# A change to a kernel

A Trainium2 kernel in raw Bass. Each change is traced through the code before it is run; then its result is given, and at the end why.

## The kernel

This version passes the check below. Parts that the changes do not touch are left out, as marked.

~~~python
import concourse.bass as bass
from concourse import mybir
from contextlib import ExitStack
F32 = mybir.dt.float32
BF16 = mybir.dt.bfloat16
I32 = mybir.dt.int32
U32 = mybir.dt.uint32
ALU = mybir.AluOpType
ACT = mybir.ActivationFunctionType
AX = mybir.AxisListType
B, S, D = 4, 256, 512
H, KVH, HD = 32, 8, 16
GROUP = H // KVH
E, TOP = 32, 2
P = 128
KT = D // P
QTS = S // P
T = B * QTS
KV = KVH * HD
QKV = D + 2 * KV
EPS = 1e-5
NMOD = 6
ORDER = [0, 2, 4, 6, 1, 3, 5, 7]
STEPS = T * KVH
SPLITS = [(0, 0), (1, 0), (0, 1)]
CAP = P
PRIM = E * CAP
OVB = (B * S * TOP - 1) // CAP
SLOTS = PRIM + OVB * CAP
BIG = 65536.0
RING = 8
KEPT = 4
C_ID, C_MASK, C_TRI, C_IOTA, C_BASE, C_THR, C_J, C_ROPE = 0, 128, 256, 384, 416, 448, 456, 472
C_END = C_ROPE + QTS * 2 * HD
def unit(n, h):
    t, i = divmod(n, KVH)
    return (t // 2) * 3 * KVH + (i if t % 2 == 0 else KVH + 2 * i + h)
WHEN = {"ln1": -19, "xh": -18.2, "hT": -16.9, "qkv": -16, "bias": -14.9, "rope": -13.9, "split": -12.9, "rest": -11.9,
# ... lines 39 to 41 left out
LEAD = 8.9
LAG = 2.2
def schedule():
    jobs = [(-18, "mods", 0), (-6.5, "mods", 1)]
    for t in range(T):
        jobs += [(KVH * t + at, name[:5] if name[:5] == "stack" else name, 5 * t + int(name[5]) if name[:5] == "stack" else t)
                 for name, at in WHEN.items()]
    jobs += [(n, "probs", n) for n in range(STEPS)]
    jobs += [(n - LEAD, "peak", n) for n in range(STEPS)]
    jobs += [(4 * i + 3 + LAG, "pv", i) for i in range(STEPS // 4)]
    return [(name, i) for _, name, i in sorted(jobs)]
def bank_uses(jobs):
    uses, n = {}, 0
    fills = {"hT": ["hT"], "qkv": ["q", "kv"], "stack": ["stack"], "peaks": ["peaks"], "wo": ["wo"], "h2T": ["h2T"], "route": ["gate"], "place": ["rank"]}
    for job, i in jobs:
        for name in ["mcol"] if (job, i) == ("mods", 0) else fills.get(job, []):
            uses[(name, i)] = n
            n += 1
    return uses, n
def program(nc, x, cT, wmod, wqkv, bqkv, wo, bo, gate, ew, eb, const, out):
    JOBS = schedule()
    USES, NUSES = bank_uses(JOBS)
    ctx = ExitStack()
    with ctx:
        def sb(name, shape, dt=F32):
            return ctx.enter_context(nc.sbuf_tensor(name, shape, dt))
        def sem(name):
            return ctx.enter_context(nc.semaphore(name))
        modrow = nc.dram_tensor("modrow", (5, B, D), F32, kind="Internal").ap()
        xs = nc.dram_tensor("xs", (SLOTS, D), F32, kind="Internal").ap()
        ys = nc.dram_tensor("ys", (SLOTS, D), F32, kind="Internal").ap()
        hs = nc.dram_tensor("hs", (T * P, D), F32, kind="Internal").ap()
        ring = sb("ring", [P, RING, KT * D])
        xt = sb("xt", [P, T, D])
        wqkv_sb = sb("wqkv_sb", [P, KT, QKV])
        wo_sb = sb("wo_sb", [P, GROUP, D])
        gate_sb = sb("gate_sb", [P, KT, E])
        bqkv_bc = sb("bqkv_bc", [P, QKV])
        eb_sb = sb("eb_sb", [E, D])
        cst = sb("cst", [P, C_END])
        identB = sb("identB", [P, P], BF16)
        maskB = sb("maskB", [P, P], BF16)
# ... lines 84 to 89 left out
        bc = sb("bc", [P, 2, 4, D])
# ... lines 91 to 95 left out
        xh = sb("xh", [P, 2, D])
        hT = sb("hT", [P, 2, KT, P])
        qk = sb("qk", [P, D + KV])
        ra = sb("ra", [P, D + KV])
        rb = sb("rb", [P, D + KV])
# ... lines 101 to 108 left out
        npart = sb("npart", [P, 3, H], BF16)
        nT = sb("nT", [96, 2, P], BF16)
        pick = sb("pick", [96, H], BF16)
        rbc = sb("rbc", [P, D])
        aT = sb("aT", [P, GROUP * P])
        xg = sb("xg", [P, D])
        t2 = sb("t2", [P, D])
# ... lines 116 to 125 left out
        cw = sb("cw", [P, TOP, T])
        oh = sb("oh", [P, TOP, T, E])
# ... lines 128 to 143 left out
        ejf = sb("ejf", [P, OVB + 1])
# ... lines 145 to 147 left out
        spare = wqkv_sb[:, :, :].rearrange("p k n -> p (k n)")
        ohd = spare[:, 0:TOP * T * E].rearrange("p (s t e) -> p s t e", s=TOP, t=T)
        nbm = spare[:, 512:768].rearrange("p (e m) -> p e m", e=E)
        ejm = spare[:, 768:1280].rearrange("p (j e) -> p j e", e=E)
        cm = spare[:, 1280:1536].rearrange("p (t e) -> p t e", t=T)
        cmT = spare[0:E, 1536:1792].rearrange("e (s q) -> e s q", s=2)
        xe = xh[:, :, :]
        xeT = hT[:, :, :, :].rearrange("p s k q -> p s (k q)")
        ye = bc[:, 1, 0:2, :]
        yg = [[rbc[:, :], aT[:, :]], [h2T[:, :], hm[:, :]], [ra[:, 0:D], rb[:, 0:D]], [qk[:, 0:D], t2[:, :]]]
        def bank(name):
            return ctx.enter_context(nc.psum_tensor(name, [P, 512], F32))
        SB = [bank(f"SB{i}") for i in range(2)]
        TB = [bank(f"TB{i}") for i in range(2)]
        OB = bank("OB")
        ZB = bank("ZB")
        GB = [bank(f"GB{i}") for i in range(2)]
# ... lines 165 to 170 left out
        ld_gate = sem("ld_gate")
        ld_w = [sem(f"ld_w{i}") for i in range(RING)]
        ld_bc = [sem(f"ld_bc{i}") for i in range(2)]
        ld_gb = sem("ld_gb")
# ... lines 175 to 223 left out
        dlt_done = sem("dlt_done")
        ex_done = sem("ex_done")
        ctl_done = sem("ctl_done")
        cm_done = sem("cm_done")
        cmT_full = sem("cmT_full")
        cmT_done = sem("cmT_done")
        eb_full = sem("eb_full")
        eb_done = sem("eb_done")
        ld_xe = [sem(f"ld_xe{i}") for i in range(2)]
        xT_full = sem("xT_full")
        xT_done = sem("xT_done")
        y_full = sem("y_full")
        y_done = sem("y_done")
        st_y = [sem(f"st_y{i}") for i in range(2)]
        ov_zero = sem("ov_zero")
        ov_h = sem("ov_h")
        ov_scat = sem("ov_scat")
        ov_w = sem("ov_w")
        ov_x = sem("ov_x")
# ... lines 243 to 245 left out
        ov_yd = sem("ov_yd")
        ov_st = sem("ov_st")
        gath = [sem(f"gath{i}") for i in range(4)]
        out_done = sem("out_done")
        st_out = sem("st_out")
        ident = cst[:, C_ID:C_ID + P]
        iota = cst[:, C_IOTA:C_IOTA + E]
        base = cst[:, C_BASE:C_BASE + E]
        rope = cst[:, C_ROPE:C_END].rearrange("p (q s d) -> p q s d", q=QTS, s=2)
        def full(eng, key):
            n = USES[key]
            eng.wait_ge(g_full[n % 2], n // 2 + 1)
            return GB[n % 2]
        def read_signal(key):
            name, i = key
            return {"mcol": (modc_done, 1), "hT": (hT_done, i + 1), "q": (qk_done, 2 * i + 1), "kv": (v_done, i + 1),
                    "stack": (stacked, i + 1), "peaks": (nT_done, i + 1),
                    "wo": (att_done, i + 1), "h2T": (h2T_done, i + 1), "gate": (lg_done, i + 1),
                    "rank": (rank_done, i + 1)}[name]
        KEYS = {n: key for key, n in USES.items()}
        def p_turned(n, k):
            c = n % 4
            at = (2 * (c % 2) + k) * 512
            return ring[:, KEPT + 2 * (n // 4 % 2) + c // 2, at:at + 512]
        block = ctx.enter_context(nc.Block())
        @block.sync
        def _(sp):
            def load_mod(m):
                sp.dma_start(ring[:, m, :], wmod[m]).then_inc(ld_w[m], 16)
            sp.dma_start(cT_sb[:, :], cT).then_inc(ld_c, 16)
            for i in range(2):
                sp.dma_start(xt[:, i, :], x[i * P:(i + 1) * P, :]).then_inc(ld_x[i], 16)
            sp.dma_start(cst[:, :], const).then_inc(ld_const, 16)
            for m in range(2):
                load_mod(m)
# ... lines 281 to 285 left out
            sp.wait_ge(ld_x[0], 16)
            sp.dma_start(xt[:, 2:T, :], x[2 * P:, :].rearrange("(t p) d -> p t d", p=P)).then_inc(ld_x[0], 16)
            sp.dma_start(wo_sb[:, :, :], wo).then_inc(ld_wo, 16)
            sp.dma_start(gate_sb[:, :, :], gate).then_inc(ld_gate, 16)
            sp.dma_start(eb_sb[:, :], eb).then_inc(ld_gate, 16)
            sp.wait_ge(mod_rows, 2)
            sp.dma_start(modrow[0], modA[64:64 + B, :]).then_inc(st_mod, 16)
            sp.dma_start(modrow[1], rowt[64:64 + B, 0, :]).then_inc(st_mod, 16)
# ... lines 294 to 297 left out
            for b in range(2):
                sp.dma_start(bc[:, b, :, :], modrow[0:4, b, :].partition_broadcast(P)).then_inc(ld_bc[b], 16)
            sp.wait_ge(mod_mm, 2)
            for e in range(KEPT):
                sp.dma_start(ring[:, e, :], ew[e]).then_inc(ld_w[e], 16)
            sp.wait_ge(pool_set, 5)
            for e in range(E):
                sp.dma_start(xs[e * CAP:(e + 1) * CAP, :].rearrange("p (w d) -> p w d", w=8), zero[:, :].unsqueeze(1).to_broadcast([P, 8, D // 8])).then_inc(st_zero, 16)
            for j in range(OVB):
                sp.dma_start(ys[PRIM + j * CAP:PRIM + (j + 1) * CAP, :].rearrange("p (w d) -> p w d", w=8),
                             zero[:, :].unsqueeze(1).to_broadcast([P, 8, D // 8])).then_inc(st_zero, 16)
            for t in range(T):
                sp.wait_ge(h2_done, t + 1)
                sp.dma_start(hs[t * P:(t + 1) * P, :], h2[:, t % 2, :]).then_inc(st_h[t % 2], 16)
                if t % 2 == 1 and t < T - 1:
                    b = t // 2 + 2
                    if b < B:
                        sp.dma_start(bc[:, b % 2, :, :], modrow[0:4, b, :].partition_broadcast(P)).then_inc(ld_bc[b % 2], 16)
                    elif b == B:
                        sp.dma_start(bc[:, 0, :, :], modrow[4].partition_broadcast(P)).then_inc(ld_gb, 16)
                if t == T - 2:
                    sp.wait_ge(pv_done, STEPS // 4)
                    for e in range(KEPT, RING):
                        sp.dma_start(ring[:, e, :], ew[e]).then_inc(ld_w[e], 16)
            for i in range(2):
                sp.wait_ge(scat[i], 16 * TOP * T // 2)
            for e in range(E):
                if e >= 2:
                    sp.wait_ge(xT_full, e - 1)
                sp.dma_start(xe[:, e % 2, :], xs[e * CAP:(e + 1) * CAP, :]).then_inc(ld_xe[e % 2], 16)
                if e >= 2 and e - 2 + RING < E:
                    sp.wait_ge(y_full, e - 1)
                    sp.dma_start(ring[:, (e - 2) % RING, :], ew[e - 2 + RING]).then_inc(ld_w[(e - 2) % RING], 16)
            sp.wait_ge(ctl_done, 1)
            more = sp.value_load(ctl[0:1, OVB:OVB + 1], min_val=0, max_val=OVB)
            with sp.If(more > 0):
                for j in range(OVB):
                    sp.dma_start(xs[PRIM + j * CAP:PRIM + (j + 1) * CAP, :].rearrange("p (w d) -> p w d", w=8), zero[:, :].unsqueeze(1).to_broadcast([P, 8, D // 8])).then_inc(ov_zero, 16)
                for i in range(2):
                    sp.wait_ge(st_h[i], 16 * T // 2)
                for t in range(T):
                    if t >= 1:
                        sp.wait_ge(ov_scat, 16 * TOP * t)
                    sp.dma_start(h2[:, 0, :], hs[t * P:(t + 1) * P, :]).then_inc(ov_h, 16)
                sp.wait_ge(ov_scat, 16 * TOP * T)
                sp.wait_ge(y_full, E)
                for j in range(OVB):
                    if j >= 1:
                        sp.wait_ge(ov_y, j)
                    of = sp.value_load(ctl[0:1, j:j + 1], min_val=0, max_val=E - 1)
                    sp.dma_start(ring[:, 0:1, :], ew[bass.ds(of, 1), :, :].rearrange("e p n -> p e n")).then_inc(ov_w, 16)
                    sp.dma_start(xe[:, 0, :], xs[PRIM + j * CAP:PRIM + (j + 1) * CAP, :]).then_inc(ov_x, 16)
            for t in range(T):
                sp.wait_ge(out_done, t + 1)
                sp.dma_start(out[t * P:(t + 1) * P, :], xt[:, t, :]).then_inc(st_out, 16)
            sp.wait_ge(st_out, 16 * T)
            for i in range(2):
                sp.wait_ge(st_h[i], 16 * T // 2)
        @block.tensor
        def _(pe):
            def fill(key):
                n = USES[key]
                if n >= 2:
                    signal, count = read_signal(KEYS[n - 2])
                    pe.wait_ge(signal, count)
                return GB[n % 2]
            def filled(ins, key):
                ins.then_inc(g_full[USES[key] % 2], 1)
            def modulation(ms):
                for m in ms:
                    pe.wait_ge(ld_w[m], 16)
                for k in range(KT):
                    for m in ms:
                        at = 32 * (m % 4)
                        mm = pe.matmul(TB[m // 4][at:at + 32, :],
                                       sil8[:, k, :, :].rearrange("p r b -> p (r b)"),
                                       ring[:, m, k * D:(k + 1) * D], start=(k == 0), stop=(k == KT - 1))
                mm.then_inc(mod_mm, 1)
            pe.wait_ge(ld_const, 16)
            pe.wait_ge(cast_done, 1)
            for job, i in JOBS:
# ... lines 379 to 492 left out
                elif job == "route":
                    bk = fill(("gate", i))
                    pe.wait_ge(h2T_done, i + 1)
                    if i == 0:
                        pe.wait_ge(ld_gate, 32)
                    for k in range(KT):
                        mm = pe.matmul(bk[:, 0:E], h2T[:, k * P:(k + 1) * P], gate_sb[:, k, :], start=(k == 0), stop=(k == KT - 1))
                    filled(mm, ("gate", i))
# ... lines 501 to 503 left out
                    pe.matmul(bk[:, 0:E], triB[:, :], cnt[:, i, :], start=True, stop=False)
                    mm = pe.matmul(bk[:, 0:E], onesB[:, :], cum[:, i, :], start=False, stop=True)
                    filled(mm, ("rank", i))
            def bias_rows(t):
                pe.wait_ge(cmT_done, t + 1)
                if t >= 2:
                    pe.wait_ge(eb_done, t - 1)
                pe.matmul(GB[t % 2][:, :], cmT[:, t % 2, :], eb_sb[:, :], start=True, stop=True).then_inc(eb_full, 1)
            pe.wait_ge(rank_done, T)
            pe.wait_ge(aT_done, T)
            pe.wait_ge(tot_ready, 1)
            pe.matmul(OB[:, 0:E], onesB[:, :], cum[:, T, :], start=True, stop=True).then_inc(tot_full, 1)
            pe.wait_ge(cm_done, 1)
            pe.wait_ge(exp_done, 3 * KVH * B)
            for t in range(T):
                if t >= 2:
                    pe.wait_ge(cmT_done, t - 1)
                pe.transpose(TB[t % 2][0:E, 0:P], cm[:, t, :], ident).then_inc(cmT_full, 1)
                if t >= 1:
                    bias_rows(t - 1)
            bias_rows(T - 1)
            for e in range(E + 1):
                if e < E:
                    pe.wait_ge(ld_xe[e % 2], 16 * (e // 2 + 1))
                    if e >= 2:
                        pe.wait_ge(xT_done, e - 1)
                    if e == 0:
                        pe.wait_ge(cmT_done, T)
                    for k in range(KT):
                        mm = pe.transpose(TB[e % 2][:, k * P:(k + 1) * P], xe[:, e % 2, k * P:(k + 1) * P], ident)
                    mm.then_inc(xT_full, 1)
                if e >= 1:
                    f = e - 1
# ... lines 537 to 539 left out
                    if f >= 2:
                        pe.wait_ge(y_done, f - 1)
                    if f == 0:
                        pe.wait_ge(eb_done, T)
                    for k in range(KT):
                        mm = pe.matmul(GB[f % 2][:, :], xeT[:, f % 2, k * P:(k + 1) * P], ring[:, r, k * D:(k + 1) * D],
                                       start=(k == 0), stop=(k == KT - 1))
                    mm.then_inc(y_full, 1)
            pe.wait_ge(ctl_done, 1)
            more = pe.value_load(ctl[0:1, OVB:OVB + 1], min_val=0, max_val=OVB)
            with pe.If(more > 0):
                pe.wait_ge(y_done, E)
                for j in range(OVB):
                    pe.wait_ge(ov_x, 16 * (j + 1))
                    for k in range(KT):
                        mm = pe.transpose(TB[0][:, k * P:(k + 1) * P], xe[:, 0, k * P:(k + 1) * P], ident)
                    mm.then_inc(ov_xT, 1)
                    pe.wait_ge(ov_w, 16 * (j + 1))
                    pe.wait_ge(ov_xTd, j + 1)
                    if j >= 1:
                        pe.wait_ge(ov_yd, j)
                    for k in range(KT):
                        mm = pe.matmul(GB[0][:, :], xeT[:, 0, k * P:(k + 1) * P], ring[:, 0, k * D:(k + 1) * D],
                                       start=(k == 0), stop=(k == KT - 1))
                    mm.then_inc(ov_y, 1)
        @block.scalar
        def _(act):
            act.wait_ge(ld_c, 16)
            act.activation(sil[:, 0, :], cT_sb[:, :], ACT.Exp, scale=-1.0).then_inc(silu_e, 1)
            for job, i in JOBS:
                if job == "hT":
# ... lines 571 to 575 left out
                    for k in range(KT):
                        ins = act.activation(hT[:, i % 2, k, :], bk[:, k * P:(k + 1) * P], ACT.Identity,
                                             bias=modcol[:, k, b:b + 1], scale=modcol[:, k, 32 + b:33 + b])
                    ins.then_inc(hT_done, 1)
                elif job == "split":
                    act.wait_ge(roped, i + 1)
                    if i >= 1:
                        full(act, ("stack", 5 * i - 1))
                    act.activation(qp[:, :, 2:4, :], rb[:, 0:D].rearrange("p (h o d) -> p h o d", o=1, d=HD).to_broadcast([P, H, 2, HD]),
                                   ACT.Copy)
                    act.activation(kp[:, :, 1, :], rb[:, D:D + KV].rearrange("p (h d) -> p h d", d=HD), ACT.Copy).then_inc(part1, 1)
                elif job == "rest":
                    act.wait_ge(rest1, i + 1)
# ... lines 589 to 591 left out
                elif job == "stack":
                    t, c = divmod(i, 5)
                    rows = full(act, (job, i))[0:96, :].bitcast(BF16)
                    if c < 4:
                        act.activation(qs[:, t % 3, 8 * c:8 * c + 8, :].rearrange("p h q -> p (h q)"), rows, ACT.Copy).then_inc(stacked, 1)
                    else:
                        act.activation(ks[:, t // 2 % 2, :, (t % 2) * P:(t % 2 + 1) * P],
                                       rows.rearrange("p (g q) -> p g q", g=KVH), ACT.Copy).then_inc(stacked, 1)
                elif job == "peaks":
                    bk = full(act, (job, i))
                    act.activation(nT[:, i % 2, :], bk[0:96, 0:P // 2].bitcast(BF16), ACT.Copy).then_inc(nT_done, 1)
                elif job == "probs":
                    for k in range(1 + i // KVH % 2):
                        u = unit(i, k)
                        act.wait_ge(t_full[u % 2], u // 2 + 1)
                        if i // 4 >= 2:
                            act.wait_ge(pv_done, i // 4 - 1)
                        act.activation(p_turned(i, k), TB[u % 2][:, :], ACT.Exp).then_inc(exp_done, 1)
                elif job == "h2T":
                    bk = full(act, ("h2T", i))
                    if i >= 1:
                        full(act, ("gate", i - 1))
                    act.activation(h2T[:, :], bk[:, :], ACT.Copy).then_inc(h2T_done, 1)
            act.wait_ge(dlt_done, 1)
            act.activation(ex[:, :], dlt[:, :], ACT.Exp).then_inc(ex_done, 1)
            for t in range(T):
                act.wait_ge(cmT_full, t + 1)
                if t >= 2:
                    act.wait_ge(eb_full, t - 1)
                act.activation(cmT[:, t % 2, :], TB[t % 2][0:E, 0:P], ACT.Copy).then_inc(cmT_done, 1)
            for e in range(E + 1):
                if e < E:
                    act.wait_ge(xT_full, e + 1)
                    if e >= 2:
                        act.wait_ge(y_full, e - 1)
                    act.activation(xeT[:, e % 2, :], TB[e % 2][:, :], ACT.Copy).then_inc(xT_done, 1)
                if e >= 1:
                    act.wait_ge(y_done, e)
                    act.dma_start(ys[(e - 1) * CAP:e * CAP, :], ye[:, (e - 1) % 2, :]).then_inc(st_y[(e - 1) % 2], 16)
            act.wait_ge(ctl_done, 1)
            more = act.value_load(ctl[0:1, OVB:OVB + 1], min_val=0, max_val=OVB)
            with act.If(more > 0):
                for j in range(OVB):
                    act.wait_ge(ov_xT, j + 1)
                    if j >= 1:
                        act.wait_ge(ov_y, j)
                    act.activation(xeT[:, 0, :], TB[0][:, :], ACT.Copy).then_inc(ov_xTd, 1)
                    act.wait_ge(ov_yd, j + 1)
                    act.dma_start(ys[PRIM + j * CAP:PRIM + (j + 1) * CAP, :], ye[:, 0, :]).then_inc(ov_st, 16)
        @block.gpsimd
        def _(pool):
            pool.memset(half[:, :], -0.5).then_inc(pool_set, 1)
# ... lines 644 to 653 left out
            for job, i in JOBS:
# ... lines 655 to 675 left out
                elif job == "wo":
                    if i % 2 == 0:
                        pool.wait_ge(ld_bc[i // 2 % 2], 16 * (i // 4 + 1))
                    if i >= 1:
                        pool.wait_ge(x2_done, i)
                    pool.tensor_tensor(xg[:, :], xt[:, i, :], bc[:, i // 2 % 2, 1, :], ALU.add).then_inc(xg_done, 1)
                elif job == "ln2":
                    pool.wait_ge(stats2, i + 1)
                    pool.tensor_tensor(rstd[:, 1, i, :], veps[:, 1, i, :], half[:, 0:1], ALU.pow).then_inc(rstd2, 1)
                elif job == "pos":
                    pool.wait_ge(pos_done, i + 1)
                    if i == 0:
                        pool.wait_ge(st_zero, 16 * (E + OVB))
                    for s in range(TOP):
                        pool.indirect_dma_start(out=xs[0:PRIM, :], in_=h2[:, i % 2, :], in_offset=None,
                                                out_offset=bass.IndirectOffsetOnAxis(ap=posi[:, s, i:i + 1], axis=0),
                                                bounds_check=PRIM - 1, oob_is_err=False).then_inc(scat[i % 2], 16)
            pool.wait_ge(ctl_done, 1)
            more = pool.value_load(ctl[0:1, OVB:OVB + 1], min_val=0, max_val=OVB)
            with pool.If(more > 0):
                pool.wait_ge(ov_zero, 16 * OVB)
                for t in range(T):
                    pool.wait_ge(ov_h, 16 * (t + 1))
                    for s in range(TOP):
                        pool.indirect_dma_start(out=xs, in_=h2[:, 0, :], in_offset=None,
                                                out_offset=bass.IndirectOffsetOnAxis(ap=ovi[:, s, t:t + 1], axis=0),
                                                bounds_check=SLOTS - 1, oob_is_err=False).then_inc(ov_scat, 16)
                pool.wait_ge(ov_st, 16 * OVB)
            for i in range(2):
                pool.wait_ge(st_y[i], 16 * E // 2)
            for t in range(T):
                if t >= 4:
                    pool.wait_ge(out_done, t - 3)
                for s in range(TOP):
                    pool.indirect_dma_start(out=yg[t % 4][s], out_offset=None, in_=ys,
                                            in_offset=bass.IndirectOffsetOnAxis(ap=posgi[:, s, t:t + 1], axis=0),
                                            bounds_check=SLOTS - 1, oob_is_err=False).then_inc(gath[t % 4], 16)
        @block.vector
        def _(dve):
            taken = [0]
            def step(ins):
                taken[0] += 1
                ins.then_inc(dve_step, 1)
                dve.wait_ge(dve_step, taken[0])
            def statistics(ln, i, done):
                step(dve.bn_stats(st6[:, ln, i, :], xt[:, i, :]))
                step(dve.bn_aggr(mv[:, ln, i, :], st6[:, ln, i, :]))
                dve.tensor_scalar(veps[:, ln, i, :], mv[:, ln, i, 1:2], EPS, None, ALU.add).then_inc(done, 1)
            def gate_rows(src, rows, out_rows):
                dve.tensor_scalar(rowt[rows, 1, :], src, 0.0, 2.0, ALU.is_ge, ALU.mult)
                step(dve.tensor_scalar(rowt[rows, 0, :], src, -1.0, 0.25, ALU.mult, ALU.max))
                step(dve.tensor_tensor(rowt[rows, 0, :], rowt[rows, 0, :], src, ALU.max))
                step(dve.scalar_tensor_tensor(out=out_rows, in0=rowt[rows, 1, :], scalar=-1.0, in1=rowt[rows, 0, :],
                                              op0=ALU.add, op1=ALU.mult))
# ... lines 730 to 740 left out
            for job, i in JOBS:
# ... lines 742 to 826 left out
                elif job == "norm":
                    step(dve.reciprocal(rbc[:, D // 2:D], ZB[:, D // 2:D]))
                    dve.wait_ge(rbc_done, i + 1)
                    if i >= 1:
                        full(dve, ("wo", i - 1))
                    dve.tensor_tensor(aT[:, :], OB[:, :], rbc[:, :], ALU.mult).then_inc(aT_done, 1)
                elif job == "x2":
                    if i % 2 == 0:
                        dve.wait_ge(ld_bc[i // 2 % 2], 16 * (i // 4 + 1))
                    bk = full(dve, ("wo", i))
                    dve.tensor_tensor(t2[:, :], bk[:, :], bc[:, i // 2 % 2, 0, :], ALU.mult).then_inc(att_done, 1)
                    dve.wait_ge(att_done, i + 1)
                    dve.wait_ge(xg_done, i + 1)
                    dve.tensor_tensor(xt[:, i, :], t2[:, :], xg[:, :], ALU.add).then_inc(x2_done, 1)
                elif job == "ln2":
                    dve.wait_ge(x2_done, i + 1)
# ... lines 843 to 845 left out
                elif job == "h2":
                    dve.wait_ge(rstd2, i + 1)
                    if i >= 2:
                        dve.wait_ge(scat[i % 2], 16 * TOP * (i // 2))
                        dve.wait_ge(st_h[i % 2], 16 * (i // 2))
                        full(dve, ("h2T", i - 2))
                    dve.scalar_tensor_tensor(out=h2[:, i % 2, :], in0=hm[:, :], scalar=rstd[:, 1, i, :],
                                             in1=bc[:, i // 2 % 2, 3, :], op0=ALU.mult, op1=ALU.add).then_inc(h2_done, 1)
                elif job == "choose":
                    bk = full(dve, ("gate", i))
                    dve.tensor_copy(lg[:, :], bk[:, 0:E]).then_inc(lg_done, 1)
                    dve.wait_ge(lg_done, i + 1)
# ... lines 858 to 862 left out
                    step(ins)
                    dve.tensor_tensor(cnt[:, i, :], oh[:, 0, i, :], oh[:, 1, i, :], ALU.add).then_inc(cnt_done, 1)
                    dve.wait_ge(cnt_done, i + 1)
                    ins = dve.tensor_tensor(cum[:, i + 1, :], cum[:, i, :], cnt[:, i, :], ALU.add)
                    if i == T - 1:
                        ins.then_inc(tot_ready, 1)
                    else:
                        step(ins)
                elif job == "pos":
                    bk = full(dve, ("rank", i))
                    dve.tensor_scalar(pa[:, 0, :], bk[:, 0:E], float(CAP), BIG, ALU.is_ge, ALU.mult)
                    dve.tensor_tensor(pa[:, 1, :], bk[:, 0:E], base, ALU.add).then_inc(rank_done, 1)
                    dve.wait_ge(rank_done, i + 1)
                    step(dve.tensor_tensor(pa[:, 0, :], pa[:, 0, :], pa[:, 1, :], ALU.add))
                    step(dve.tensor_tensor(pp[:, :, :], oh[:, :, i, :], pa[:, 0:1, :].to_broadcast([P, TOP, E]), ALU.mult))
                    step(dve.tensor_reduce(pos[:, :, i], pp[:, :, :], AX.X, ALU.add))
                    dve.tensor_copy(posi[:, :, i], pos[:, :, i]).then_inc(pos_done, 1)
            dve.tensor_tensor(dlt[:, :], top[:, :, 1], top[:, :, 0], ALU.subtract).then_inc(dlt_done, 1)
            dve.wait_ge(ex_done, 1)
            step(dve.tensor_scalar(e1[:, :], ex[:, :], 1.0, None, ALU.add))
            step(dve.reciprocal(cw[:, 0, :], e1[:, :]))
            step(dve.tensor_tensor(cw[:, 1, :], ex[:, :], cw[:, 0, :], ALU.mult))
            for s in range(TOP):
                ins = dve.tensor_tensor(ohd[:, s, :, :], oh[:, s, :, :], cw[:, s, :].unsqueeze(2).to_broadcast([P, T, E]), ALU.mult)
            step(ins)
            dve.tensor_tensor(cm[:, :, :], ohd[:, 0, :, :], ohd[:, 1, :, :], ALU.add).then_inc(cm_done, 1)
            dve.wait_ge(cm_done, 1)
            dve.wait_ge(tot_full, 1)
            step(dve.tensor_tensor(nbm[:, :, :], OB[:, 0:E].unsqueeze(2).to_broadcast([P, E, 8]),
                                   cst[:, C_THR:C_THR + 8].unsqueeze(1).to_broadcast([P, E, 8]), ALU.is_gt))
# ... lines 893 to 909 left out
                                   cst[:, C_J:C_J + OVB + 1].unsqueeze(2).to_broadcast([P, OVB + 1, E]), ALU.is_le))
            step(dve.tensor_reduce(ejf[:, :], ejm[:, :, :], AX.X, ALU.add))
            step(dve.tensor_copy(ejf[:, OVB:OVB + 1], inc[:, E - 1:E]))
            dve.tensor_scalar(ctl[:, :], ejf[:, :], float(E - 1), None, ALU.min).then_inc(ctl_done, 1)
            dve.wait_ge(ld_gb, 16)
            for t in range(T):
                dve.wait_ge(eb_full, t + 1)
                dve.tensor_tensor(t2[:, :], GB[t % 2][:, :], bc[:, 0, t // 2, :], ALU.mult).then_inc(eb_done, 1)
                dve.wait_ge(eb_done, t + 1)
                step(dve.tensor_tensor(xt[:, t, :], xt[:, t, :], t2[:, :], ALU.add))
            for e in range(E):
                dve.wait_ge(y_full, e + 1)
                if e >= 2:
                    dve.wait_ge(st_y[e % 2], 16 * (e // 2))
                dve.tensor_copy(ye[:, e % 2, :], GB[e % 2][:, :]).then_inc(y_done, 1)
            more = dve.value_load(ctl[0:1, OVB:OVB + 1], min_val=0, max_val=OVB)
            with dve.If(more > 0):
                for i in range(2):
                    dve.wait_ge(st_y[i], 16 * E // 2)
                for j in range(OVB):
                    dve.wait_ge(ov_y, j + 1)
                    if j >= 1:
                        dve.wait_ge(ov_st, 16 * j)
                    dve.tensor_copy(ye[:, 0, :], GB[0][:, :]).then_inc(ov_yd, 1)
            for t in range(T):
                ya, yb = yg[t % 4]
                dve.wait_ge(gath[t % 4], 16 * TOP * (t // 4 + 1))
                step(dve.tensor_scalar(ya, ya, cw[:, 0, t:t + 1], None, ALU.mult))
                step(dve.scalar_tensor_tensor(out=yb, in0=yb, scalar=cw[:, 1, t:t + 1], in1=ya, op0=ALU.mult, op1=ALU.add))
                step(dve.tensor_tensor(yb, yb, bc[:, 0, t // 2, :], ALU.mult))
                dve.tensor_tensor(xt[:, t, :], xt[:, t, :], yb, ALU.add).then_inc(out_done, 1)
def constants():
    import numpy as np
# ... lines 943 to 948 left out
    c[:, C_BASE:C_BASE + E] = np.arange(E) * CAP
    c[:, C_THR:C_THR + 8] = np.arange(1, 9) * CAP
    c[:, C_J:C_J + OVB + 1] = np.arange(OVB + 1)
    inv = (1.0 / np.float32(10000.0) ** (np.arange(0, HD, 2, dtype=np.float32) / np.float32(HD))).astype(np.float32)
    angle = np.arange(S, dtype=np.float32)[:, None] * inv[None, :]
    cos, sin = 0.5 * np.cos(angle), 0.5 * np.sin(angle)
    table = np.stack([np.stack([cos, cos], -1).reshape(S, HD), np.stack([-sin, sin], -1).reshape(S, HD)], 1)
    c[:, C_ROPE:C_END] = table.reshape(QTS, P, 2, HD).transpose(1, 0, 2, 3).reshape(P, -1)
    return c
def kernel(**inputs):
# ... lines 959 to 977 left out
    args = [nc.dram_tensor(k, v.shape, mybir.dt.from_np(v.dtype), kind="ExternalInput").ap() for k, v in arrays.items()]
    out = nc.dram_tensor("out", (B * S, D), F32, kind="ExternalOutput").ap()
# ... lines 980 to 983 left out
~~~

## The check

Each version is built for the chip and then run in the instruction-level simulator with its race detector on. The run must end, and the outputs must be finite and agree with the reference within bounds. A version can fail by a data race, a semaphore race, a deadlock, NaN or inf, wrong values, a read of memory that it has not written, or a refusal by the build. The simulator fills memory that was never written with NaN and refuses most reads of bytes that still belong to an earlier tile.

## Change 1, to the kernel above

~~~diff
--- before.py
+++ after.py
@@ -30,7 +30,7 @@
 BIG = 65536.0
 RING = 8
 KEPT = 4
-C_ID, C_MASK, C_TRI, C_IOTA, C_BASE, C_THR, C_J, C_ROPE = 0, 128, 256, 384, 416, 448, 456, 472
+C_ID, C_MASK, C_TRI, C_IOTA, C_BASE, C_THR, C_J, C_MOD, C_ROPE = 0, 128, 256, 384, 416, 448, 456, 472, 473
 C_END = C_ROPE + QTS * 2 * HD
 def unit(n, h):
     t, i = divmod(n, KVH)
@@ -77,7 +77,7 @@
         wo_sb = sb("wo_sb", [P, GROUP, D])
         gate_sb = sb("gate_sb", [P, KT, E])
         bqkv_bc = sb("bqkv_bc", [P, QKV])
-        eb_sb = sb("eb_sb", [E, D])
+        eb_sb = sb("eb_sb", [3 * E, D])
         cst = sb("cst", [P, C_END])
         identB = sb("identB", [P, P], BF16)
         maskB = sb("maskB", [P, P], BF16)
@@ -109,6 +109,7 @@
         npart = sb("npart", [P, 3, H], BF16)
         nT = sb("nT", [96, 2, P], BF16)
         pick = sb("pick", [96, H], BF16)
+        opick = sb("opick", [96, OVB], BF16)
         rbc = sb("rbc", [P, D])
         aT = sb("aT", [P, GROUP * P])
         xg = sb("xg", [P, D])
@@ -149,11 +150,10 @@
         ohd = spare[:, 0:TOP * T * E].rearrange("p (s t e) -> p s t e", s=TOP, t=T)
         nbm = spare[:, 512:768].rearrange("p (e m) -> p e m", e=E)
         ejm = spare[:, 768:1280].rearrange("p (j e) -> p j e", e=E)
-        cm = spare[:, 1280:1536].rearrange("p (t e) -> p t e", t=T)
-        cmT = spare[0:E, 1536:1792].rearrange("e (s q) -> e s q", s=2)
-        xe = xh[:, :, :]
+        ebp = spare[0:3 * E, 1792:2048].bitcast(BF16)
+        xe = [xh[:, 0, :], xh[:, 1, :], ra[:, 0:D], rb[:, 0:D]]
         xeT = hT[:, :, :, :].rearrange("p s k q -> p s (k q)")
-        ye = bc[:, 1, 0:2, :]
+        ye = [bc[:, 1, i, :] for i in range(4)]
         yg = [[rbc[:, :], aT[:, :]], [h2T[:, :], hm[:, :]], [ra[:, 0:D], rb[:, 0:D]], [qk[:, 0:D], t2[:, :]]]
         def bank(name):
             return ctx.enter_context(nc.psum_tensor(name, [P, 512], F32))
@@ -224,17 +224,14 @@
         dlt_done = sem("dlt_done")
         ex_done = sem("ex_done")
         ctl_done = sem("ctl_done")
-        cm_done = sem("cm_done")
-        cmT_full = sem("cmT_full")
-        cmT_done = sem("cmT_done")
-        eb_full = sem("eb_full")
-        eb_done = sem("eb_done")
-        ld_xe = [sem(f"ld_xe{i}") for i in range(2)]
+        ebp_done = sem("ebp_done")
+        ya_done = sem("ya_done")
+        ld_xe = [sem(f"ld_xe{i}") for i in range(4)]
         xT_full = sem("xT_full")
         xT_done = sem("xT_done")
         y_full = sem("y_full")
         y_done = sem("y_done")
-        st_y = [sem(f"st_y{i}") for i in range(2)]
+        st_y = [sem(f"st_y{i}") for i in range(4)]
         ov_zero = sem("ov_zero")
         ov_h = sem("ov_h")
         ov_scat = sem("ov_scat")
@@ -287,7 +284,8 @@
             sp.dma_start(xt[:, 2:T, :], x[2 * P:, :].rearrange("(t p) d -> p t d", p=P)).then_inc(ld_x[0], 16)
             sp.dma_start(wo_sb[:, :, :], wo).then_inc(ld_wo, 16)
             sp.dma_start(gate_sb[:, :, :], gate).then_inc(ld_gate, 16)
-            sp.dma_start(eb_sb[:, :], eb).then_inc(ld_gate, 16)
+            for w in range(3):
+                sp.dma_start(eb_sb[32 * w:32 * (w + 1), :], eb).then_inc(ld_gate, 16)
             sp.wait_ge(mod_rows, 2)
             sp.dma_start(modrow[0], modA[64:64 + B, :]).then_inc(st_mod, 16)
             sp.dma_start(modrow[1], rowt[64:64 + B, 0, :]).then_inc(st_mod, 16)
@@ -322,9 +320,9 @@
             for i in range(2):
                 sp.wait_ge(scat[i], 16 * TOP * T // 2)
             for e in range(E):
-                if e >= 2:
-                    sp.wait_ge(xT_full, e - 1)
-                sp.dma_start(xe[:, e % 2, :], xs[e * CAP:(e + 1) * CAP, :]).then_inc(ld_xe[e % 2], 16)
+                if e >= 4:
+                    sp.wait_ge(xT_full, e - 3)
+                sp.dma_start(xe[e % 4], xs[e * CAP:(e + 1) * CAP, :]).then_inc(ld_xe[e % 4], 16)
                 if e >= 2 and e - 2 + RING < E:
                     sp.wait_ge(y_full, e - 1)
                     sp.dma_start(ring[:, (e - 2) % RING, :], ew[e - 2 + RING]).then_inc(ld_w[(e - 2) % RING], 16)
@@ -346,7 +344,7 @@
                         sp.wait_ge(ov_y, j)
                     of = sp.value_load(ctl[0:1, j:j + 1], min_val=0, max_val=E - 1)
                     sp.dma_start(ring[:, 0:1, :], ew[bass.ds(of, 1), :, :].rearrange("e p n -> p e n")).then_inc(ov_w, 16)
-                    sp.dma_start(xe[:, 0, :], xs[PRIM + j * CAP:PRIM + (j + 1) * CAP, :]).then_inc(ov_x, 16)
+                    sp.dma_start(xe[0], xs[PRIM + j * CAP:PRIM + (j + 1) * CAP, :]).then_inc(ov_x, 16)
             for t in range(T):
                 sp.wait_ge(out_done, t + 1)
                 sp.dma_start(out[t * P:(t + 1) * P, :], xt[:, t, :]).then_inc(st_out, 16)
@@ -494,7 +492,7 @@
                     bk = fill(("gate", i))
                     pe.wait_ge(h2T_done, i + 1)
                     if i == 0:
-                        pe.wait_ge(ld_gate, 32)
+                        pe.wait_ge(ld_gate, 64)
                     for k in range(KT):
                         mm = pe.matmul(bk[:, 0:E], h2T[:, k * P:(k + 1) * P], gate_sb[:, k, :], start=(k == 0), stop=(k == KT - 1))
                     filled(mm, ("gate", i))
@@ -504,33 +502,18 @@
                     pe.matmul(bk[:, 0:E], triB[:, :], cnt[:, i, :], start=True, stop=False)
                     mm = pe.matmul(bk[:, 0:E], onesB[:, :], cum[:, i, :], start=False, stop=True)
                     filled(mm, ("rank", i))
-            def bias_rows(t):
-                pe.wait_ge(cmT_done, t + 1)
-                if t >= 2:
-                    pe.wait_ge(eb_done, t - 1)
-                pe.matmul(GB[t % 2][:, :], cmT[:, t % 2, :], eb_sb[:, :], start=True, stop=True).then_inc(eb_full, 1)
             pe.wait_ge(rank_done, T)
             pe.wait_ge(aT_done, T)
             pe.wait_ge(tot_ready, 1)
             pe.matmul(OB[:, 0:E], onesB[:, :], cum[:, T, :], start=True, stop=True).then_inc(tot_full, 1)
-            pe.wait_ge(cm_done, 1)
             pe.wait_ge(exp_done, 3 * KVH * B)
-            for t in range(T):
-                if t >= 2:
-                    pe.wait_ge(cmT_done, t - 1)
-                pe.transpose(TB[t % 2][0:E, 0:P], cm[:, t, :], ident).then_inc(cmT_full, 1)
-                if t >= 1:
-                    bias_rows(t - 1)
-            bias_rows(T - 1)
             for e in range(E + 1):
                 if e < E:
-                    pe.wait_ge(ld_xe[e % 2], 16 * (e // 2 + 1))
+                    pe.wait_ge(ld_xe[e % 4], 16 * (e // 4 + 1))
                     if e >= 2:
                         pe.wait_ge(xT_done, e - 1)
-                    if e == 0:
-                        pe.wait_ge(cmT_done, T)
-                    for k in range(KT):
-                        mm = pe.transpose(TB[e % 2][:, k * P:(k + 1) * P], xe[:, e % 2, k * P:(k + 1) * P], ident)
+                    for k in range(KT):
+                        mm = pe.transpose(TB[e % 2][:, k * P:(k + 1) * P], xe[e % 4][:, k * P:(k + 1) * P], ident)
                     mm.then_inc(xT_full, 1)
                 if e >= 1:
                     f = e - 1
@@ -540,10 +523,11 @@
                     if f >= 2:
                         pe.wait_ge(y_done, f - 1)
                     if f == 0:
-                        pe.wait_ge(eb_done, T)
-                    for k in range(KT):
-                        mm = pe.matmul(GB[f % 2][:, :], xeT[:, f % 2, k * P:(k + 1) * P], ring[:, r, k * D:(k + 1) * D],
-                                       start=(k == 0), stop=(k == KT - 1))
+                        pe.wait_ge(ebp_done, 6)
+                    for k in range(KT):
+                        pe.matmul(GB[f % 2][:, :], xeT[:, f % 2, k * P:(k + 1) * P], ring[:, r, k * D:(k + 1) * D],
+                                  start=(k == 0), stop=False)
+                    mm = pe.matmul(GB[f % 2][:, :], pick[:, f:f + 1].to_broadcast([96, P]), ebp, start=False, stop=True)
                     mm.then_inc(y_full, 1)
             pe.wait_ge(ctl_done, 1)
             more = pe.value_load(ctl[0:1, OVB:OVB + 1], min_val=0, max_val=OVB)
@@ -552,15 +536,16 @@
                 for j in range(OVB):
                     pe.wait_ge(ov_x, 16 * (j + 1))
                     for k in range(KT):
-                        mm = pe.transpose(TB[0][:, k * P:(k + 1) * P], xe[:, 0, k * P:(k + 1) * P], ident)
+                        mm = pe.transpose(TB[0][:, k * P:(k + 1) * P], xe[0][:, k * P:(k + 1) * P], ident)
                     mm.then_inc(ov_xT, 1)
                     pe.wait_ge(ov_w, 16 * (j + 1))
                     pe.wait_ge(ov_xTd, j + 1)
                     if j >= 1:
                         pe.wait_ge(ov_yd, j)
                     for k in range(KT):
-                        mm = pe.matmul(GB[0][:, :], xeT[:, 0, k * P:(k + 1) * P], ring[:, 0, k * D:(k + 1) * D],
-                                       start=(k == 0), stop=(k == KT - 1))
+                        pe.matmul(GB[0][:, :], xeT[:, 0, k * P:(k + 1) * P], ring[:, 0, k * D:(k + 1) * D],
+                                  start=(k == 0), stop=False)
+                    mm = pe.matmul(GB[0][:, :], opick[:, j:j + 1].to_broadcast([96, P]), ebp, start=False, stop=True)
                     mm.then_inc(ov_y, 1)
         @block.scalar
         def _(act):
@@ -614,11 +599,6 @@
                     act.activation(h2T[:, :], bk[:, :], ACT.Copy).then_inc(h2T_done, 1)
             act.wait_ge(dlt_done, 1)
             act.activation(ex[:, :], dlt[:, :], ACT.Exp).then_inc(ex_done, 1)
-            for t in range(T):
-                act.wait_ge(cmT_full, t + 1)
-                if t >= 2:
-                    act.wait_ge(eb_full, t - 1)
-                act.activation(cmT[:, t % 2, :], TB[t % 2][0:E, 0:P], ACT.Copy).then_inc(cmT_done, 1)
             for e in range(E + 1):
                 if e < E:
                     act.wait_ge(xT_full, e + 1)
@@ -627,7 +607,7 @@
                     act.activation(xeT[:, e % 2, :], TB[e % 2][:, :], ACT.Copy).then_inc(xT_done, 1)
                 if e >= 1:
                     act.wait_ge(y_done, e)
-                    act.dma_start(ys[(e - 1) * CAP:e * CAP, :], ye[:, (e - 1) % 2, :]).then_inc(st_y[(e - 1) % 2], 16)
+                    act.dma_start(ys[(e - 1) * CAP:e * CAP, :], ye[(e - 1) % 4]).then_inc(st_y[(e - 1) % 4], 16)
             act.wait_ge(ctl_done, 1)
             more = act.value_load(ctl[0:1, OVB:OVB + 1], min_val=0, max_val=OVB)
             with act.If(more > 0):
@@ -637,7 +617,10 @@
                         act.wait_ge(ov_y, j)
                     act.activation(xeT[:, 0, :], TB[0][:, :], ACT.Copy).then_inc(ov_xTd, 1)
                     act.wait_ge(ov_yd, j + 1)
-                    act.dma_start(ys[PRIM + j * CAP:PRIM + (j + 1) * CAP, :], ye[:, 0, :]).then_inc(ov_st, 16)
+                    act.dma_start(ys[PRIM + j * CAP:PRIM + (j + 1) * CAP, :], ye[0]).then_inc(ov_st, 16)
+            for t in range(T):
+                act.wait_ge(gath[t % 4], 16 * TOP * (t // 4 + 1))
+                act.activation(yg[t % 4][0], yg[t % 4][0], ACT.Copy, scale=cw[:, 0, t:t + 1]).then_inc(ya_done, 1)
         @block.gpsimd
         def _(pool):
             pool.memset(half[:, :], -0.5).then_inc(pool_set, 1)
@@ -690,6 +673,19 @@
                         pool.indirect_dma_start(out=xs[0:PRIM, :], in_=h2[:, i % 2, :], in_offset=None,
                                                 out_offset=bass.IndirectOffsetOnAxis(ap=posi[:, s, i:i + 1], axis=0),
                                                 bounds_check=PRIM - 1, oob_is_err=False).then_inc(scat[i % 2], 16)
+            full(pool, ("kv", T - 1))
+            pool.wait_ge(ld_gate, 64)
+            lower = [slice(32, 64), slice(64, 96)]
+            parts = [(ebp, eb_sb[:, :], None), (eb_sb[:, :], eb_sb[:, :], ebp)]
+            for rows in lower:
+                parts.append((ebp[rows, :], eb_sb[rows, :], None))
+            rows = lower[1]
+            parts += [(eb_sb[rows, :], eb_sb[rows, :], ebp[rows, :]), (ebp[rows, :], eb_sb[rows, :], None)]
+            for n, (to, at, less) in enumerate(parts):
+                if n:
+                    pool.wait_ge(ebp_done, n)
+                ins = pool.tensor_copy(to, at) if less is None else pool.tensor_tensor(to, at, less, ALU.subtract)
+                ins.then_inc(ebp_done, 1)
             pool.wait_ge(ctl_done, 1)
             more = pool.value_load(ctl[0:1, OVB:OVB + 1], min_val=0, max_val=OVB)
             with pool.If(more > 0):
@@ -701,8 +697,8 @@
                                                 out_offset=bass.IndirectOffsetOnAxis(ap=ovi[:, s, t:t + 1], axis=0),
                                                 bounds_check=SLOTS - 1, oob_is_err=False).then_inc(ov_scat, 16)
                 pool.wait_ge(ov_st, 16 * OVB)
-            for i in range(2):
-                pool.wait_ge(st_y[i], 16 * E // 2)
+            for i in range(4):
+                pool.wait_ge(st_y[i], 16 * E // 4)
             for t in range(T):
                 if t >= 4:
                     pool.wait_ge(out_done, t - 3)
@@ -882,11 +878,6 @@
             step(dve.tensor_scalar(e1[:, :], ex[:, :], 1.0, None, ALU.add))
             step(dve.reciprocal(cw[:, 0, :], e1[:, :]))
             step(dve.tensor_tensor(cw[:, 1, :], ex[:, :], cw[:, 0, :], ALU.mult))
-            for s in range(TOP):
-                ins = dve.tensor_tensor(ohd[:, s, :, :], oh[:, s, :, :], cw[:, s, :].unsqueeze(2).to_broadcast([P, T, E]), ALU.mult)
-            step(ins)
-            dve.tensor_tensor(cm[:, :, :], ohd[:, 0, :, :], ohd[:, 1, :, :], ALU.add).then_inc(cm_done, 1)
-            dve.wait_ge(cm_done, 1)
             dve.wait_ge(tot_full, 1)
             step(dve.tensor_tensor(nbm[:, :, :], OB[:, 0:E].unsqueeze(2).to_broadcast([P, E, 8]),
                                    cst[:, C_THR:C_THR + 8].unsqueeze(1).to_broadcast([P, E, 8]), ALU.is_gt))
@@ -910,31 +901,27 @@
                                    cst[:, C_J:C_J + OVB + 1].unsqueeze(2).to_broadcast([P, OVB + 1, E]), ALU.is_le))
             step(dve.tensor_reduce(ejf[:, :], ejm[:, :, :], AX.X, ALU.add))
             step(dve.tensor_copy(ejf[:, OVB:OVB + 1], inc[:, E - 1:E]))
+            dve.tensor_scalar(opick[:, :], ejf[0:96, 0:OVB], cst[0:96, C_MOD:C_MOD + 1], None, ALU.is_equal)
             dve.tensor_scalar(ctl[:, :], ejf[:, :], float(E - 1), None, ALU.min).then_inc(ctl_done, 1)
-            dve.wait_ge(ld_gb, 16)
-            for t in range(T):
-                dve.wait_ge(eb_full, t + 1)
-                dve.tensor_tensor(t2[:, :], GB[t % 2][:, :], bc[:, 0, t // 2, :], ALU.mult).then_inc(eb_done, 1)
-                dve.wait_ge(eb_done, t + 1)
-                step(dve.tensor_tensor(xt[:, t, :], xt[:, t, :], t2[:, :], ALU.add))
             for e in range(E):
                 dve.wait_ge(y_full, e + 1)
-                if e >= 2:
-                    dve.wait_ge(st_y[e % 2], 16 * (e // 2))
-                dve.tensor_copy(ye[:, e % 2, :], GB[e % 2][:, :]).then_inc(y_done, 1)
+                if e >= 4:
+                    dve.wait_ge(st_y[e % 4], 16 * (e // 4))
+                dve.tensor_copy(ye[e % 4], GB[e % 2][:, :]).then_inc(y_done, 1)
             more = dve.value_load(ctl[0:1, OVB:OVB + 1], min_val=0, max_val=OVB)
             with dve.If(more > 0):
-                for i in range(2):
-                    dve.wait_ge(st_y[i], 16 * E // 2)
+                for i in range(4):
+                    dve.wait_ge(st_y[i], 16 * E // 4)
                 for j in range(OVB):
                     dve.wait_ge(ov_y, j + 1)
                     if j >= 1:
                         dve.wait_ge(ov_st, 16 * j)
-                    dve.tensor_copy(ye[:, 0, :], GB[0][:, :]).then_inc(ov_yd, 1)
+                    dve.tensor_copy(ye[0], GB[0][:, :]).then_inc(ov_yd, 1)
+            dve.wait_ge(ld_gb, 16)
             for t in range(T):
                 ya, yb = yg[t % 4]
                 dve.wait_ge(gath[t % 4], 16 * TOP * (t // 4 + 1))
-                step(dve.tensor_scalar(ya, ya, cw[:, 0, t:t + 1], None, ALU.mult))
+                dve.wait_ge(ya_done, t + 1)
                 step(dve.scalar_tensor_tensor(out=yb, in0=yb, scalar=cw[:, 1, t:t + 1], in1=ya, op0=ALU.mult, op1=ALU.add))
                 step(dve.tensor_tensor(yb, yb, bc[:, 0, t // 2, :], ALU.mult))
                 dve.tensor_tensor(xt[:, t, :], xt[:, t, :], yb, ALU.add).then_inc(out_done, 1)
@@ -949,6 +936,7 @@
     c[:, C_BASE:C_BASE + E] = np.arange(E) * CAP
     c[:, C_THR:C_THR + 8] = np.arange(1, 9) * CAP
     c[:, C_J:C_J + OVB + 1] = np.arange(OVB + 1)
+    c[:, C_MOD] = r % E
     inv = (1.0 / np.float32(10000.0) ** (np.arange(0, HD, 2, dtype=np.float32) / np.float32(HD))).astype(np.float32)
     angle = np.arange(S, dtype=np.float32)[:, None] * inv[None, :]
     cos, sin = 0.5 * np.cos(angle), 0.5 * np.sin(angle)
~~~

### Trace

1. Hunks in order.
 - `C_MOD` = 472 is inserted and `C_ROPE` moves to 473.
 - `eb_sb` becomes [96, 512], and `opick` [96, 15] BF16 is new.
 - `cm` and `cmT` go. `ebp` is `spare[0:96, 1792:2048]` seen as BF16.
 - `xe` becomes four buffers (`xh` halves, `ra`, `rb`), and `ye` becomes four rows of `bc[:, 1]`.
 - Five semaphores go; `ebp_done`, `ya_done`, two `ld_xe` and two `st_y` come.
 - SP: three loads of `eb`, and a four-deep `xe` ring.
 - PE: `ld_gate` 64, the bias_rows block is removed, and a fifth matmul adds the bias per expert and per overflow block.
 - ACT: the `cmT` copies go, the `ye` store is re-indexed, and a final scaling loop is added.
 - Pool: the three-way split of `eb` is added, and `st_y` waits change.
 - DVE: `cm` and the `xt` bias update go, `opick` is added, `ye` is four deep, the `ld_gb` wait moves, and the first combine multiply goes to ACT.
 - Constants: `c[:, C_MOD] = r % E`.

2. Constants. OVB = 2047 // 128 = 15, so `C_J` fills 456..471 and 472 is free. `C_END` = 473 + 64 = 537, and every rope access goes through `C_ROPE`. The definition of `r` and the size of `c` are in left-out lines. Growth is 4 bytes in `cst` and 30 in `opick`, before padding. `eb_sb` keeps its 2048 bytes per partition. Semaphores grow by 6 − 5 = 1.

3. Is `ebp` legal, and free when Pool writes it? `wqkv_sb` has 4 × 768 = 3072 floats per partition. Floats 1792..2047 give 512 bf16 values, which equals D. The printed DVE scratch is 0:512, 512:768 and 768:1280, all disjoint from it. The old contents are weights read by the qkv matmuls. Pool first does `full(pool, ("kv", T - 1))`, which waits for the increment on the last kv matmul; the Trainium skill's TensorE page says matmuls complete in program order, so every earlier qkv read has ended. Whether lines 893-909 use 1792:2048 cannot be seen; the printed views give no name for it.

4. The split by hand. `ld_gate` receives the gate load and three bias loads, 4 × 16 = 64, and both waiters ask for the full 64.
 - n=0: `ebp` = bf16(eb) on 96 rows.
 - n=1: `eb_sb` = eb − hi.
 - n=2 and n=3: rows 32:64 and 64:96 of `ebp` get bf16(residual).
 - n=4: rows 64:96 of `eb_sb` lose the middle part.
 - n=5: rows 64:96 of `ebp` get the low part.

 Each n waits for `ebp_done` n, so read-after-write on Pool is covered. The count ends at 6, which matches `pe.wait_ge(ebp_done, 6)`. Rows 0:32, 32:64 and 64:96 hold hi, mid and low. Everything is SBUF, so Pool may touch it.

5. Does the bias matmul add the right row? The stationary operand is column f of `pick`, [96, 1] broadcast to 128 columns, and the moving operand is [96, 512] bf16. The output is one full bank. With H = E = 32 and 96 = 3 × 32, the column must be one at rows f, f+32 and f+64. The lines that fill `pick` are left out; its shape beside `npart` [P, 3, H] fits that reading. Flags: k=0 has start=True, k=1..3 have neither, and the bias has stop=True. The first matmul sets the bits for all 128 × 512 elements, so the bf16 one accumulates. The operand dtype changes within the group; both operands of each matmul agree.

6. `opick`. `ejf` is complete after `step(...)`, and the new `tensor_scalar` compares `ejf[0:96, 0:15]` with partition mod 32. `ejf` holds the expert index on every partition, since OB came from an all-ones matmul. A value of 32 gives a zero column, but such a block is unused, and `ctl` clamps it to 31. No increment hangs on this instruction; the next DVE instruction increments `ctl_done`, and PE waits for that. Is it covered? The PSUM page states that VectorE's queue is strict FIFO, and the VectorE page's DRAIN section states that the next operation waits for the pipe to empty. The writer therefore precedes the increment, with a whole instruction between.

7. Removed waits on PE. `cm_done` and `cmT_done` also protected banks.
 - TB[0] at e=0: the last readers are the Exps, and `exp_done` 3·8·4 = 96 equals all units.
 - GB[0] and GB[1] at f=0: every `fill` waited for the reader of n−2, leaving the last two uses. `rank_done` T comes from DVE's read of the last rank bank, which follows the `choose` that read the gate bank. An ACT read of `h2T` precedes `h2T_done`, which the gate matmul awaited.
 - OB: `aT_done` T remains before its write, and expert matmuls use GB only.

8. `xe` four deep. e=0..3 load after `scat[i]` ≥ 128. `ra` and `rb` are new targets at e=2,3. ACT's last read of `rb` is rest T−1, before its `h2T` copy, which leads through `h2T_done`, gate, DVE `pos`, `pos_done` and the scatters to SP. DVE or Pool uses precede the same chain. At e=4, `xT_full` ≥ 1 means the transposes of expert 0 are complete. At e=31 it is ≥ 28, so expert 27 is out of slot 3. PE waits for `ld_xe` 16 at e=0..3, 32 at e=4, and 128 at e=31; eight loads per slot give 128. The ring reload at e waits for `y_full` e−1, which PE reaches in its iteration e−1 with loads already issued, so no cycle forms.

9. `ye` four deep. Stores of e use slot e%4; DVE at e=4 waits for `st_y[0]` 16, and at e=31 for `st_y[3]` 112, seven stores. The totals 16·32//4 = 128 match Pool and the overflow branch. Could rows 2 and 3 of `bc[:, 1]` still be needed? Batch 3 uses them in tiles 6 and 7 up to `h2`, printed on DVE before `ye`. Pool's read of row 1 is closed by `xg_done`. The gate rows used at the end lie in `bc[:, 0]`, untouched, and `ld_gb` is waited before their first read.

10. Overflow branch. `xe[0]` reload comes after `y_full` E, and for j ≥ 1 after `ov_y` j. `ov_y` is now on the bias matmul, the last in order. GB[0] is guarded by `y_done` E and then `ov_yd`.

11. Final combine. ACT t=0 waits for `gath[0]` 32, scales `rbc` in place by `cw[:, 0, 0:1]`, and increments `ya_done`. DVE waits for 1 before reading `ya`. Pool's t=4 refill waits for `out_done` 1, behind both. At t=7 both wait for `gath[3]` 64. `cw` was stepped before `ctl_done`, which ACT waited for. Gathers into `ra` and `rb` follow all stores, hence all transposes. A [P, 1] scale is allowed by the ScalarE page; the printed code uses one with Identity, not with Copy, so the builder's handling of Copy is a small residue.

12. Arithmetic. Before, `xt` gained (Σ cw·eb)·g. Now y = xW + eb is weighted by cw and multiplied by g, which is the same sum. Every token's slot gets its own expert's bias. Three bf16 parts keep nearly fp32 precision.

13. Weighing. No printed line leaves a fault. The riskiest new access is Pool's write of `ebp` over the qkv weights, closed by `full(pool, ("kv", T - 1))`. The remaining doubt is the unseen contents of `pick`, `r`, and the builder's view of Copy with a pointer scale. The forecast is a pass.

Verdict before the run: it passes the check (chance of passing: 84 in 100).

### Result

The version failed with a data race.

~~~text
RaceCondition: Serialization hazard (Pool instruction with Q7 core 2 reading SBUF partitions 32-47 then Pool instruction with Q7 core 0 reading SBUF partitions 32-47): the earlier instruction completes at semaphore $169 >= 128 and engine Pool has only waited for $169 >= 96 when the current instruction issues; two Q7 cores both reading, or both writing, the same 16 SBUF partitions at the same time can corrupt data and hang the Pool engine (seen on trn2 hardware). Make the Pool engine wait for the earlier instruction's completion before it issues the current one.
Earlier instruction:
I-5069 :  PL DMACopy out=[dt.float32@xs_set:[[512, 4096], [1, 512]]] in=[dt.float32@h2_set:[[1024, 128], [1, 512]], dt.int32@posi_set+14:[[16, 128], [1, 1]], R[Pool_val_4095_5067]] queue=qPoolDynamic mode=Copy oob_is_err=False cce_op=AluOpType.bypass single_packet=False ant_dge_precooked=False  update:S[scat0]+=16
Current instruction:
I-5085 :  PL TensorCopy wait:S[ebp_done]>=2 out=[dt.bfloat16@wqkv_sb_set+200192:[[6144, 32], [1, 512]]] in=[dt.float32@eb_sb_set+16384:[[512, 32], [1, 512]]]  update:S[ebp_done]++1
~~~

## Trying a fix

The message pairs two Pool instructions. I-5069 is the "pos" scatter with `posi_set+14` (s=1, i=6): Q7 core 2 reads partitions 32-47, and it completes at `scat[0]` 128, four tiles times two scatters times 16. I-5085 is the new `tensor_copy` of rows 32:64 (n=2). Its cores count from its start partition, so core 0 reads 32-47. Its wait `ebp_done` >= 2 does not cover the scatter. Pool knows `scat[0]` >= 96 through DVE's "h2" wait of tile 6. The `lower` slices set this off. Tile 7's scatters on `scat[1]` are equally open, as are rows 64:96 (n=3 to 5). Pool needs both totals, 128 each; waiting once before the split covers every offset part. Later gathers follow `ebp_done` 6 through PE, `y_full` and `st_y`.

~~~diff
--- before.py
+++ after.py
@@ -676,4 +676,6 @@
             full(pool, ("kv", T - 1))
             pool.wait_ge(ld_gate, 64)
+            for i in range(2):
+                pool.wait_ge(scat[i], 16 * TOP * T // 2)
             lower = [slice(32, 64), slice(64, 96)]
             parts = [(ebp, eb_sb[:, :], None), (eb_sb[:, :], eb_sb[:, :], ebp)]
~~~

Both waits ask for 16 * 2 * 8 // 2 = 128, the final total of each semaphore, so every scatter has completed before a part starts at partition 32 or 64. All sixteen scatters are already issued by Pool there, and none depends on the split, so no cycle forms. No memory or semaphore is added. The remaining risk is a second fault hidden by this one: left-out Pool uses, the filling of `pick`, the new `ra` and `rb` loads, or Copy with a pointer scale. Chance of passing: 84 in 100.

The patched version passed the check.

The pass confirms that with both `scat` totals awaited no race is left in this run; the patched version was not run on a chip. The patch cures the fault and keeps the change whole. It gives up the overlap of parts n=0 and n=1 with the last scatters: those parts start at partition 0, so by the rule the same two waits just before n=2 would do; that placement was not run.

## Why change 1 failed

The deciding rule comes from the message and from how Pool shares out its work: two Q7 cores must not both read, or both write, the same 16 partitions at once, and in a Pool compute instruction the cores are counted from the operand's start partition. Before the change, the printed Pool compute instructions started at partition 0, so each core kept to its own rows. The hazard is real on trn2: the message says that it can corrupt data and hang the Pool engine.

The trace in hindsight. Step 4 stopped too early. Two of its sentences are true but do not cover this hazard: "Each n waits for `ebp_done` n, so read-after-write on Pool is covered" and "Everything is SBUF, so Pool may touch it". It ordered the six parts among themselves and did not look at their neighbour on the same engine, the `indirect_dma_start` loop whose last `scat` increments Pool did not await. It also did not ask which Q7 cores serve an operand that starts at 32 or 64. `slice(32, 64)` and `slice(64, 96)` were printed, and so was the stretch of Pool code with no `scat` wait. The GPSIMD page warns that consecutive Pool instructions are no barrier between cores.

Step 13's claim that no printed line leaves a fault falls with step 4.

To carry over. When two Pool instructions, indirect DMAs included, both read or both write the same 16 partitions through different Q7 cores, as when a compute operand of one of them, earlier or later, starts at partition 32 or 64, check that Pool knows the earlier one complete, by a wait, directly or through another engine (for an indirect DMA to its full completion count), or by an explicit drain, before it issues the later one. A chain of waits among the new instructions does not cover the old indirect DMAs before them.
